# A change to a kernel

A Trainium2 kernel in Tile for eight cores. Each change is traced through the code before it is run; then its result is given, and at the end why.

## The inputs

From the reference program:

~~~python
kernel_name = 'mk_metaformer_d1_conv_nhwc512_r4_12a823'
~~~

The reference program's inputs, by name, type and shape, before any split over the cores:

~~~text
x: bfloat16 [2, 16, 64, 128]
L0_conv_ln_s_g: bfloat16 [4, 128]
L0_conv_ln_s_b: bfloat16 [4, 128]
L0_conv_w_qkv_s: bfloat16 [4, 128, 384]
L0_conv_w_out_s: bfloat16 [4, 128, 128]
L0_conv_b_out_s: bfloat16 [4, 128]
L0_conv_ln_t_g: bfloat16 [4, 128]
L0_conv_ln_t_b: bfloat16 [4, 128]
L0_conv_w_qkv_t: bfloat16 [4, 128, 384]
L0_conv_w_out_t: bfloat16 [4, 128, 128]
L0_conv_b_out_t: bfloat16 [4, 128]
L0_conv_ln_f_g: bfloat16 [4, 128]
L0_conv_ln_f_b: bfloat16 [4, 128]
L0_ffn_Wr: bfloat16 [128, 8]
L0_ffn_W1: bfloat16 [8, 128, 512]
L0_ffn_W2: bfloat16 [8, 512, 128]
~~~

## The kernel

This version passes the check below.

~~~python
import numpy as np
from concourse import mybir, bass
import concourse.tile as tile
BF = mybir.dt.bfloat16
F32 = mybir.dt.float32
ALU = mybir.AluOpType
ACT = mybir.ActivationFunctionType
DEPTH = 4
NE = 8
GROUP = [list(range(8))]
LN_EPS_C = 1e-6
LN_EPS = 1e-5
MASKED = -1.0e9
SCORE_LIMIT = 70.0
def input_shard_spec():
    return {"x": ("core_a", ("core_b", "hbm"), None, None)}
def _tables():
    f = 1.0 / 10000.0 ** (np.arange(0, 16, 2, dtype=np.float64) / 16)
    row = np.arange(128)
    r32 = row % 32
    fr = f[(r32 % 16) // 2][:, None]
    sgn = np.where(row % 2 == 0, -1.0, 1.0)[:, None]
    lo = (r32 < 16)[:, None]
    def rot(pos):
        a = np.concatenate([pos, pos])[None, :] * fr
        c, s = np.cos(a), np.sin(a) * sgn
        return np.concatenate([c, s, c * lo, c * ~lo, s * lo, s * ~lo], 1)
    j = np.arange(64)
    tabs = [rot(j.astype(np.float64)), rot((j // 4).astype(np.float64))]
    ident = np.eye(128)
    mk = ((j % 4)[None, :] == r32[:, None]).astype(np.float64)
    mq = np.where((j % 4)[None, :] == r32[:, None], 0.0, MASKED) * (r32 < 4)[:, None]
    pa, pb = np.zeros((128, 128)), np.zeros((128, 128))
    for c in range(8):
        for q in range(2):
            for k in range(8):
                n = c * 16 + q * 8 + k
                pa[n, q * 64 + c * 8 + k] = 1
                pb[n, c * 16 + (k // 4) * 8 + q * 4 + k % 4] = 1
    hm = (row[:, None] // 16 == np.arange(8)[None, :]).astype(np.float64)
    cst = np.concatenate([ident, mk, mq, mq, pa, pb, pa.T, hm], 1)
    other = row[:, None] // 64 != row[None, :] // 64
    far = np.concatenate([other, other | (row[:, None] % 4 != row[None, :] % 4)], 1) * MASKED
    return tabs, cst, far
def kernel(tc, ins, outs):
    import ml_dtypes
    nc = tc.nc
    V, S, G, T = nc.vector, nc.scalar, nc.gpsimd, nc.tensor
    x, out = ins["x"], outs[0]
    tab_np, cst_np, far_np = _tables()
    tab_d = [nc.inline_tensor(t.astype(ml_dtypes.bfloat16), name=f"rot_tab{i}") for i, t in enumerate(tab_np)]
    cst_d = nc.inline_tensor(cst_np.astype(ml_dtypes.bfloat16), name="cst_tab")
    far_d = nc.inline_tensor(far_np.astype(ml_dtypes.bfloat16), name="far_tab")
    with (
        tc.sbuf_pool(name="cst", bufs=1) as cp,
        tc.sbuf_pool(name="wk", bufs=2) as wk,
        tc.sbuf_pool(name="big", bufs=1) as bp,
    ):
        ps = tc.psum_pool(name="ps", bufs=1)
        pp = ps.__enter__()
        x_in = cp.tile([128, 2, 128], BF, name="x_in")
        x_nat = cp.tile([128, 2, 128], BF, name="x_nat")
        nc.sync.dma_start(out=x_nat[:], in_=x[0].rearrange("(u s) p d -> (s p) u d", u=2))
        names = ("w_qkv_s", "w_out_s", "w_qkv_t", "w_out_t")
        W = {}
        for n, w in zip(names, (384, 128, 384, 128)):
            W[n] = cp.tile([128, DEPTH, w], BF, name=n)
        src = {n: ins["L0_conv_" + n] for n in names}
        cst = cp.tile([128, 712], BF, name="cst")
        tabs = [cp.tile([128, 768], BF, name=f"tab{i}") for i in range(2)]
        brow = cp.tile([1, 2, DEPTH * 128], BF, name="brow")
        bc = cp.tile([128, 6, DEPTH, 128], BF, name="bc")
        bcn = ("b_out_s", "b_out_t", "ln_f_b", "ln_f_g", "ln_s_g", "ln_t_g")
        def load_bc(q):
            nc.sync.dma_start(out=bc[:, q], in_=ins["L0_conv_" + bcn[q]][:, :].partition_broadcast(128))
        S.dma_start(out=W["w_qkv_s"][:, 0], in_=src["w_qkv_s"][0])
        load_bc(4)
        nc.sync.dma_start(out=cst[:], in_=cst_d[:, :])
        for q, n in enumerate(("ln_s_b", "ln_t_b")):
            nc.sync.dma_start(out=brow[:, q], in_=ins["L0_conv_" + n].rearrange("l d -> (l d)").unsqueeze(0))
        nc.sync.dma_start(out=tabs[0][:], in_=tab_d[0][:, :])
        S.preload_act_table_set("natural_log_exp_and_others")
        load_bc(0)
        nc.sync.dma_start(out=W["w_out_s"][:, 0], in_=src["w_out_s"][0])
        load_bc(5)
        nc.sync.dma_start(out=W["w_qkv_t"][:, 0], in_=src["w_qkv_t"][0])
        nc.sync.dma_start(out=W["w_out_t"][:, 0], in_=src["w_out_t"][0])
        nc.sync.dma_start(out=tabs[1][:], in_=tab_d[1][:, :])
        for q in (1, 2, 3):
            load_bc(q)
        for n in names:
            nc.sync.dma_start(out=W[n][:, 1:], in_=src[n][1:].rearrange("l d n -> d l n"))
        wr = cp.tile([128, NE], BF, name="wr")
        nc.sync.dma_start(out=wr[:], in_=ins["L0_ffn_Wr"][:, :])
        gbc = cp.tile([128, 4, DEPTH], BF, name="gbc")
        for q, n in enumerate(("ln_s_g", "ln_t_g", "ln_s_b", "ln_t_b")):
            nc.sync.dma_start(out=gbc[:, q], in_=ins["L0_conv_" + n].rearrange("l d -> d l"), allow_slow_non_contiguous=True)
        far = cp.tile([128, 2, 128], BF, name="far")
        nc.sync.dma_start(out=far[:].rearrange("p c j -> p (c j)"), in_=far_d[:, :])
        w1 = cp.tile([128, NE, 512], BF, name="w1")
        w2 = cp.tile([128, NE, 4, 128], BF, name="w2")
        ident = cst[:, 0:128]
        mk, mqm = cst[:, 128:192], cst[:, 192:320]
        hmask = cst[:, 704:712]
        perm_a, perm_b, perm_c = cst[:, 320:448], cst[:, 448:576], cst[:, 576:704]
        eps_c = cp.tile([128, 1], F32, name="eps_c")
        V.memset(eps_c[:], LN_EPS_C)
        eps = cp.tile([128, 1], F32, name="eps")
        V.memset(eps[:], LN_EPS)
        eps_cs = cp.tile([128, 1], F32, name="eps_cs")
        V.memset(eps_cs[:], LN_EPS * LN_EPS_C)
        ones = cp.tile([1, 128], BF, name="ones")
        V.memset(ones[:], 1.0)
        hmask_ones = cp.tile([8, 1], BF, name="hmask_ones")
        V.memset(hmask_ones[:], 1.0)
        vts = []
        for i in range(4):
            vt = cp.tile([128, 8, 17], BF, name=f"vt{i}")
            V.memset(vt[:], 1.0)
            vts.append(vt)
        wsw = {}
        def swap(n, l0, l1, eng):
            t = cp.tile([128, l1 - l0, 256], BF, name=f"sw_{n}_{l0}")
            for e in range(2):
                eng.tensor_copy(t[:, :, e::2], W[n][:, l0:l1, 1 - e:256:2])
            for l in range(l0, l1):
                wsw[n, l] = t[:, l - l0]
        def stats(src_ap, epst, u, sfx=""):
            st = wk.tile([128, 6], F32, name="st", tag=f"st{sfx}{u}")
            V.bn_stats(st[:], src_ap)
            mv = wk.tile([128, 2], F32, name="mv", tag=f"mv{sfx}{u}")
            V.bn_aggr(mv[:], st[:])
            r = wk.tile([128, 1], F32, name="r", tag=f"r{sfx}{u}")
            S.activation(r[:], mv[:, 1:2], ACT.Ln, bias=epst[:])
            rs = wk.tile([128, 1], F32, name="rs", tag=f"rs{sfx}{u}")
            S.activation(rs[:], r[:], ACT.Exp, scale=-0.5)
            return mv, rs
        def norm(dst, src_ap, mv, rs):
            V.tensor_scalar(dst, src_ap, mv[:, 0:1], rs[:], ALU.subtract, ALU.mult)
        def bank(kind, u, shape=(128, 512)):
            return pp.tile(list(shape), F32, name=f"{kind}{u}", tag=f"{kind}{u}")
        def two(kind, u):
            return bank(kind, u, (128, 2, 512))
        def stats_steps(t, src_ap, epst, u, sc=1.0):
            yield t
            st = wk.tile([128, 6], F32, name="st", tag=f"st{u}")
            V.bn_stats(st[:], src_ap)
            yield t + 0.33
            mv = wk.tile([128, 2], F32, name="mv", tag=f"mv{u}")
            V.bn_aggr(mv[:], st[:])
            yield t + 0.5
            r = wk.tile([128, 1], F32, name="r", tag=f"r{u}")
            S.activation(r[:], mv[:, 1:2], ACT.Ln, bias=epst[:], scale=sc)
            rs = wk.tile([128, 1], F32, name="rs", tag=f"rs{u}")
            return mv, r, rs
        def ln_T(t, src_ap, epst, u, perm, dst, g, b, pt, late, extra=None, sc=1.0):
            def bias():
                T.matmul(pt, b, ones[:], start=True, stop=False, skip_group_check=True)
            if not late:
                yield t
                bias()
            mv, r, rs = yield from stats_steps(t, src_ap, epst, u, sc)
            yield t + 0.62
            xh = wk.tile([128, 128], BF, name="xh", tag=f"xh{u}")
            V.scalar_tensor_tensor(xh[:], src_ap, mv[:, 0:1], g, ALU.subtract, ALU.mult)
            yield t + 0.8
            S.activation(rs[:], r[:], ACT.Exp, scale=-0.5)
            if late:
                yield t + 0.81
                bias()
            if extra:
                yield t + 0.85
                extra()
            yield t + 1.1
            pr = wk.tile([128, 128], BF, name="pr", tag=f"pr{u}")
            V.tensor_scalar(pr[:], perm, rs[:], None, ALU.mult)
            yield t + 1.4
            T.matmul(pt, xh[:], pr[:], start=False, stop=True, skip_group_check=True)
            yield t + 1.7
            pv = pt
            if len(dst.shape) == 3:
                pv = pv.rearrange("p (r j) -> p r j", j=dst.shape[2])
            S.copy(dst, pv)
        def drive(*gens):
            live = [[next(g), i, g] for i, g in enumerate(gens)]
            while live:
                one = min(live)
                try:
                    one[0] = next(one[2])
                except StopIteration:
                    live.remove(one)
        def split(name, u, src_ap):
            hi = wk.tile([128, 128], BF, name=name + "h", tag=f"{name}h{u}")
            G.tensor_copy(hi[:], src_ap)
            lo = wk.tile([128, 128], BF, name=name + "l", tag=f"{name}l{u}")
            G.tensor_tensor(lo[:], src_ap, hi[:], ALU.subtract)
            return hi, lo
        STEP = dict(
            qkv=(0.0, 0.26), mk=(0.42, 1.5), mq=(0.76, 1.7), kk=(1.36, 2.05), v=(0.95, 1.4), vt=(1.46, 1.6), evk=(0, 0.9), evq=(0, 1.2),
            mask=(1.0, 2.25), sc=(1.64, 2.3), e=(2.05, 2.7), pv=(2.8, 3.45), rc=(3.3, 3.95), o=(3.55, 4.2), T=(3.9, 4.55),
            res=(4.0, 4.05), oT=(4.2, 4.85), z=(4.65, 5.25), ln=(4.95, 5.55))
        def attn(t, u, xT, n, l, vt, tb, masked, perm, dst, dst_j, res, safe, Y=None):
            w, ws = W[n][:, l], wsw[n, l]
            at = {k: t + v[u] for k, v in STEP.items()}
            yield at["qkv"]
            X = two("X", u)
            Y = Y or two("Y", u)
            T.matmul(X[:, 0, 0:128], w[:, 128:256], xT, start=True, stop=True)
            T.matmul(X[:, 0, 128:256], ws[:, 128:256], xT, start=True, stop=True)
            T.matmul(Y[:, 0, 0:128], w[:, 0:128], xT, start=True, stop=True)
            T.matmul(Y[:, 0, 128:256], ws[:, 0:128], xT, start=True, stop=True)
            kx, qx = X[:, 0, 0:256], Y[:, 0, 0:256]
            if u:
                yield at["evk"]
                kx = wk.tile([128, 256], BF, name="kx", tag="kx")
                S.copy(kx[:], X[:, 0, 0:256])
                kx = kx[:]
                yield at["evq"]
                qx = wk.tile([128, 256], BF, name="qx", tag="qx")
                S.copy(qx[:], Y[:, 0, 0:256])
                qx = qx[:]
            mk_ = wk.tile([128, 2, 128], BF, name="mk", tag=f"mk{u}")
            mq = wk.tile([128, 2, 2, 128], BF, name="mq", tag=f"mq{u}")
            kk = wk.tile([128, 128], BF, name="kk", tag=f"kk{u}")
            def value():
                T.matmul(X[:, 1, 0:128], xT, w[:, 256:384], start=True, stop=True)
            def rot_k():
                V.tensor_tensor(mk_[:].rearrange("p c t -> p (c t)"), kx, tb[:, 0:256], ALU.mult)
            def rot_q():
                V.tensor_tensor(mq[:], qx.rearrange("p (c t) -> p c t", c=2).unsqueeze(2).to_broadcast([128, 2, 2, 128]),
                                tb[:, 256:768].rearrange("p (c a t) -> p c a t", c=2, a=2), ALU.mult)
            def sum_k():
                V.tensor_tensor(kk[:], mk_[:, 0], mk_[:, 1], ALU.add)
            def ev_v():
                S.copy(vt[:, :, 0:16], X[:, 1, 0:128].rearrange("p (h e) -> p h e", e=16))
            for _, name, f in sorted((at[k], k, f) for k, f in (("mk", rot_k), ("mq", rot_q), ("kk", sum_k), ("v", value), ("vt", ev_v))):
                yield at[name]
                f()
            if safe:
                qq = wk.tile([128, 2, 128], BF, name="qq", tag="qq")
                G.tensor_tensor(qq[:], mq[:, 0], mq[:, 1], ALU.add)
                sc = two("X", u)
                sv = sc.rearrange("p b (h j) -> p (b h) j", h=4)
                for b in range(2):
                    T.matmul(sc[:, b], ident, far[:, int(masked)].unsqueeze(1).to_broadcast([128, 4, 128]),
                             start=True, stop=False, skip_group_check=True)
                for h in range(8):
                    r = slice(32 * (h // 2), 32 * (h // 2) + 32)
                    T.matmul(sv[:, h], qq[r, h % 2], kk[r, :], start=False, stop=True, skip_group_check=True)
                mx = wk.tile([128, 8, 1], F32, name="mxs", tag="mxs")
                V.reduce_max(mx[:], sv, axis=mybir.AxisListType.X)
                sb = wk.tile([128, 8, 128], F32, name="sb", tag="sb")
                V.tensor_tensor(sb[:], sv, mx[:].to_broadcast([128, 8, 128]), ALU.subtract)
                e2 = wk.tile([128, 8, 128], BF, name="e2", tag="e2")
                S.activation(e2[:].rearrange("p h j -> p (h j)"), sb[:].rearrange("p h j -> p (h j)"), ACT.Exp, scale=0.25)
                et = two("Y", u).rearrange("p b (h j) -> p (b h) j", h=4)
                for h in range(8):
                    T.matmul(et[:, h], e2[:, h], ident, start=True, stop=True, skip_group_check=True)
                e = wk.tile([128, 8, 128], BF, name="es", tag="es")
                S.copy(e[:], et)
                yield at["pv"]
                pvt = two("X", u)
                pv = pvt[:, 0]
                pvh = pv[:, 0:136].rearrange("p (h e) -> p h e", e=17)
                for h in range(8):
                    T.matmul(pvh[:, h], e[:, h], vt[:, h], start=True, stop=True, skip_group_check=True)
            else:
                if masked:
                    yield at["mask"]
                sct = [two("X", u), two("Y", u)]
                if masked:
                    for i in range(4):
                        for s in range(2):
                            T.matmul(sct[i // 2][64 * s:64 * s + 64, i % 2, 0:128], mk[32 * i:32 * i + 32, :], mqm[32 * i:32 * i + 32, :],
                                     start=True, stop=False, skip_group_check=True)
                yield at["sc"]
                scv = [x[:, :, 0:128].rearrange("p i (a j) -> p i a j", a=2) for x in sct]
                for i2 in range(2):
                    for c in range(2):
                        for i in (2 * i2, 2 * i2 + 1):
                            for s in range(2):
                                r = slice(32 * i, 32 * i + 32)
                                q = slice(64 * s, 64 * s + 64)
                                first, last = (not masked) and c == 0, c == 1
                                T.matmul(scv[i2][q, i % 2], kk[r, q], mq[r, c, :, q], start=first, stop=last, skip_group_check=True)
                e = [wk.tile([128, 2, 128], BF, name="e", tag=f"e{u}{i2}") for i2 in range(2)]
                yield at["e"]
                for i2 in range(2):
                    S.activation(e[i2][:], sct[i2][:, :, 0:128], ACT.Exp, scale=0.25)
                yield at["pv"]
                pvt = two("X", u)
                pv = pvt[:, 0]
                pvh = pv[:, 0:136].rearrange("p (h e) -> p h e", e=17)
                for i in range(4):
                    for a in range(2):
                        for s in range(2):
                            T.matmul(pvh[64 * s:64 * s + 64, 2 * i + a, :], e[i // 2][64 * s:64 * s + 64, i % 2, a * 64:a * 64 + 64],
                                     vt[64 * s:64 * s + 64, 2 * i + a, :], start=True, stop=True, skip_group_check=True)
            yield at["rc"]
            rc = wk.tile([128, 8, 1], F32, name="rc", tag=f"rc{u}")
            V.reciprocal(rc[:], pvh[:, :, 16:17])
            yield at["o"]
            o = wk.tile([128, 128], BF, name="o", tag=f"o{u}")
            V.tensor_tensor(o[:].rearrange("p (h e) -> p h e", e=16), pvh[:, :, 0:16],
                            rc[:].to_broadcast([128, 8, 16]), ALU.mult)
            yield at["T"]
            T.matmul(pv[:, 256:384], o[:], perm, start=True, stop=True)
            yield at["res"]
            z = two("Y", u)
            res(z[:, 0, 0:128])
            yield at["oT"]
            po = pv[:, 256:384]
            if dst_j:
                po = po.rearrange("p (a j) -> p a j", j=dst_j)
            S.copy(dst, po)
            return pvt[:, 1, 0:128], z[:, 0, 0:128]
        swap("w_qkv_s", 0, 1, V)
        xr = [bp.tile([128, 128], F32, name=f"xr{u}", tag=f"xr{u}", bufs=2) for u in range(2)]
        def first(u):
            yield 1.0
            px = two("X", u)
            T.matmul(px[:, 0, 0:128], perm_c, x_nat[:, u], start=True, stop=True)
            yield 1.45
            V.tensor_copy(x_in[:, u], px[:, 0, 0:128])
            mv, r, rs = yield from stats_steps(1.5 + 0.05 * u, x_in[:, u], eps_c, u)
            yield 2.1
            S.activation(rs[:], r[:], ACT.Exp, scale=-0.5)
            yield 2.2 + 0.1 * u
            norm(xr[u][:], x_in[:, u], mv, rs)
        def warm(t, n, kind):
            w = two(*kind)
            for i in range(n):
                yield t + 0.43 * i
                T.matmul(w[:, 0], cst[:, 0:128], cst[:, 0:512], start=True, stop=True)
        order = tc.manual_schedule(engines={mybir.EngineType.PE, mybir.EngineType.Activation, mybir.EngineType.DVE})
        order.__enter__()
        wsq = [cp.tile([128, DEPTH, 256], BF, name=f"wsq{k}") for k in range(2)]
        g2 = cp.tile([128, 2, DEPTH], BF, name="g2")
        flag_i = cp.tile([1, 1], mybir.dt.int32, name="flag_i")
        gt = {}
        def guard_part(part):
            if part < 2:
                S.activation(wsq[part][:], W[("w_qkv_s", "w_qkv_t")[part]][:, :, 0:256], ACT.Square)
                if part:
                    V.tensor_tensor(g2[:], gbc[:, 0:2], gbc[:, 0:2], ALU.mult)
                return
            fl = two("X", 0)
            if part == 2:
                for k in range(2):
                    for j in range(DEPTH):
                        for c in range(2):
                            col = c * 8 + k * DEPTH + j
                            T.matmul(fl[:, 0, col:col + 1], wsq[k][:, j, c * 128:c * 128 + 128], g2[:, k, j:j + 1], start=True, stop=True)
                            w = W[("w_qkv_s", "w_qkv_t")[k]][:, j, c * 128:c * 128 + 128]
                            T.matmul(fl[:, 0, 16 + col:17 + col], w, gbc[:, 2 + k, j:j + 1], start=True, stop=True)
                ab = wk.tile([128, 32], F32, name="ab", tag="ab")
                V.tensor_copy(ab[:], fl[:, 0, 0:32])
                b5 = wk.tile([128, 16], F32, name="b5", tag="b5")
                V.scalar_tensor_tensor(b5[:], ab[:, 16:32], 5.0, ab[:, 16:32], ALU.mult, ALU.mult)
                gt["qk"] = qk = wk.tile([128, 16], BF, name="qk", tag="qk")
                V.scalar_tensor_tensor(qk[:], ab[:, 0:16], 160.0, b5[:], ALU.mult, ALU.add)
            elif part == 3:
                T.matmul(fl[0:8, 0, 0:16], hmask, gt["qk"][:], start=True, stop=True)
                hs = wk.tile([8, 16], F32, name="hs", tag="hs")
                V.tensor_copy(hs[:], fl[0:8, 0, 0:16])
                pr = wk.tile([8, 8], F32, name="prd", tag="prd")
                V.tensor_tensor(pr[:], hs[:, 0:8], hs[:, 8:16], ALU.mult)
                V.tensor_scalar(pr[:], pr[:], 16.0 * SCORE_LIMIT * SCORE_LIMIT, None, ALU.is_gt)
                gt["fm"] = fm = wk.tile([8, 1], BF, name="fm", tag="fm")
                V.reduce_max(fm[:], pr[:], axis=mybir.AxisListType.X)
            else:
                T.matmul(fl[0:1, 0, 0:1], gt["fm"][:], hmask_ones[0:8, 0:1], start=True, stop=True)
                V.tensor_copy(flag_i[:], fl[0:1, 0, 0:1])
        def layers(xr, safe):
            sfx = "s" if safe else ""
            for l in range(DEPTH):
                send = bp.tile([128, 8, 2, 16], BF, name=f"send{l}{sfx}")
                recv = bp.tile([128, 2, 8, 16], BF, name=f"recv{l}{sfx}")
                xs2 = [None, None]
                xf = [None, None]
                xss = [None, None]
                def spatial(u):
                    xt = wk.tile([128, 128], BF, name="xt", tag=f"xt{u}")
                    gb = bc[:, 4, l], brow[:, 0, 128 * l:128 * l + 128]
                    t = 0.26 * u
                    yield t
                    Y = two("Y", u)
                    pt = Y[:, 1, 0:128]
                    if l == 0 and not safe:
                        yield from ln_T(t, x_nat[:, u], eps_cs, u, ident, xt[:], *gb, pt, False, sc=1.0 + LN_EPS)
                        yield 2.35 + 0.1 * u
                    else:
                        yield from ln_T(t, xr[u][:], eps, u, perm_a, xt[:], *gb, pt, False)
                    xb = wk.tile([128, 128], F32, name="xb", tag=f"xb{u}")
                    G.tensor_tensor(xb[:], xr[u][:], bc[:, 0, l], ALU.add)
                    xbs = split("xb", u, xb[:])
                    btx = wk.tile([128, 128], F32, name="btx", tag=f"btx{u}")
                    G.tensor_tensor(btx[:], bc[:, 1, l], xr[u][:], ALU.subtract)
                    xf[u] = wk.tile([128, 128], F32, name="xf", tag=f"xf{u}")
                    G.tensor_tensor(xf[u][:], xr[u][:], bc[:, 2, l], ALU.add)
                    if l == DEPTH - 1:
                        G.tensor_tensor(xf[u][:], xf[u][:], x_in[:, u], ALU.add)
                    oT = wk.tile([128, 128], BF, name="oT", tag=f"oT{u}")
                    def res(z):
                        T.matmul(z, ident, xbs[0][:], start=True, stop=False, skip_group_check=True)
                        T.matmul(z, ident, xbs[1][:], start=False, stop=False, skip_group_check=True)
                    pt, z = yield from attn(2.0, u, xt[:], "w_qkv_s", l, vts[u], tabs[0], False, perm_c, oT[:], 0, res, safe, Y)
                    yield 2.0 + STEP["z"][u]
                    T.matmul(z, oT[:], W["w_out_s"][:, l], start=False, stop=True, skip_group_check=True)
                    xs2[u] = wk.tile([128, 128], F32, name="xs2", tag=f"xs2{u}")
                    dst = send[:, :, :, 8 * u:8 * u + 8].rearrange("p r h j -> p (r h) j")
                    yield from ln_T(2.0 + STEP["ln"][u], z, eps, u, perm_b, dst, bc[:, 5, l], brow[:, 1, 128 * l:128 * l + 128], pt, True,
                                    extra=lambda: V.tensor_tensor(xs2[u][:], z, btx[:], ALU.add))
                if l == 0 and not safe:
                    drive(spatial(0), spatial(1), first(0), first(1))
                else:
                    drive(spatial(0), spatial(1))
                if not safe and l:
                    guard_part(2 * l - 2)
                if l == 0 and not safe:
                    swap("w_qkv_t", 0, 1, G)
                with tc.collective(replica_groups=GROUP, shared_outs=[recv[:]], sems=1) as cc:
                    (rsem,) = cc.sems
                    cc.remote_dma_broadcast_einops(recv[:], send[:], remote_sem=rsem,
                                                   rearrange="R p S h f -> S p h R f")
                    cc.wait_inc(rsem, 16, acquire=[recv[:]])
                for u in range(2):
                    xss[u] = split("xs", u, xs2[u][:])
                if l == 0 and not safe:
                    G.tensor_copy(w1[0:1, 0, 0:1], recv[0:1, 0, 0, 0:1])
                    nc.sync.dma_start(out=w1[:], in_=ins["L0_ffn_W1"].rearrange("e d f -> d e f"))
                if l == 1 and not safe:
                    G.tensor_copy(w2[0:1, 0, 0, 0:1], recv[0:1, 0, 0, 0:1])
                    nc.sync.dma_start(out=w2[:], in_=ins["L0_ffn_W2"].rearrange("e (p c) d -> p e c d", c=4))
                osend = bp.tile([128, 8, 32], BF, name=f"osend{l}{sfx}")
                orecv = bp.tile([128, 2, 8, 16], BF, name=f"orecv{l}{sfx}")
                zt = [None, None]
                def temporal(h):
                    xv = recv[:, h].rearrange("p r j -> p (r j)")
                    dst = osend[:].rearrange("p r (t j) -> p (r t) j", j=8)[:, :, 4 * h:4 * h + 4]
                    def res(z):
                        T.matmul(z, ident, xss[h][0][:], start=True, stop=False, skip_group_check=True)
                        T.matmul(z, ident, xss[h][1][:], start=False, stop=False, skip_group_check=True)
                    _, zt[h] = yield from attn(0.0, h, xv, "w_qkv_t", l, vts[2 + h], tabs[1], True, ident, dst, 4, res, safe)
                drive(temporal(0), temporal(1))
                if not safe and l in (1, 2):
                    guard_part(2 * l - 1)
                with tc.collective(replica_groups=GROUP, shared_outs=[orecv[:]], sems=1) as cc:
                    (rsem,) = cc.sems
                    cc.remote_dma_broadcast_einops(orecv[:], osend[:].rearrange("p r (u f) -> p r u f", u=2), remote_sem=rsem,
                                                   rearrange="R p S u f -> S p u R f")
                    cc.wait_inc(rsem, 16, acquire=[orecv[:]])
                if l == 0 and not safe:
                    swap("w_qkv_s", 1, DEPTH, G)
                    swap("w_qkv_t", 1, DEPTH, G)
                xn = [bp.tile([128, 128], F32, name=f"xr{u}", tag=f"xr{u}", bufs=2) for u in range(2)]
                def final(u):
                    t = 0.2 * u
                    ot = orecv[:, u].rearrange("p r j -> p (r j)")
                    z = zt[u]
                    yield t - 1.0
                    T.matmul(z, ot, W["w_out_t"][:, l], start=False, stop=True, skip_group_check=True)
                    mv, r, rs = yield from stats_steps(t, z, eps, u)
                    yield t + 0.55
                    uu = wk.tile([128, 128], F32, name="uu", tag=f"uu{u}")
                    V.scalar_tensor_tensor(uu[:], z, mv[:, 0:1], bc[:, 3, l], ALU.subtract, ALU.mult)
                    yield t + 0.8
                    S.activation(rs[:], r[:], ACT.Exp, scale=-0.5)
                    yield t + 1.1
                    V.scalar_tensor_tensor(xn[u][:], uu[:], rs[:], xf[u][:], ALU.mult, ALU.add)
                drive(final(0), final(1), *([warm(-0.7, 5, ("X", 0))] if l == DEPTH - 1 and not safe else []))
                xr = xn
            return xr
        perm_f = bp.tile([128, 128], F32, name="perm_f")
        G.tensor_copy(perm_f[:], perm_a)
        ov = out.rearrange("b t p d -> (b t p) d").rearrange("(r u q) d -> q r u d", r=8, u=2)
        every = [bp.tile([128, 8, 128], BF, name=f"every{u}") for u in range(2)]
        def new_psum(name):
            nonlocal ps, pp
            ps.__exit__(None, None, None)
            ps = tc.psum_pool(name=name, bufs=1)
            pp = ps.__enter__()
        def small(i):
            return bank("y", i % 4, (128, 2, 128))
        def moe(xr, sfx, ready):
            xmT = [bp.tile([128, 128], BF, name=f"xmT{u}{sfx}") for u in range(2)]
            gate = bp.tile([128, 2, 8], F32, name=f"gate{sfx}")
            acc = [[bp.tile([128, 128], F32, name=f"acc{u}{i}{sfx}") for i in range(2)] for u in range(2)]
            mine = [bp.tile([128, 128], BF, name=f"mine{u}{sfx}") for u in range(2)]
            pc = two("X", 1)
            def ln(u):
                t = 0.2 * u
                mv, r, rs = yield from stats_steps(t, xr[u][:], eps, u)
                T.matmul(pc[:, u, 0:128], perm_f[:], xr[u][:], start=True, stop=True)
                yield t + 0.8
                S.activation(rs[:], r[:], ACT.Exp, scale=-0.5)
                if u:
                    S.preload_act_table_set("gelu_and_others")
                yield t + 1.1
                xm = wk.tile([128, 128], BF, name="xm", tag=f"xm{u}")
                norm(xm[:], xr[u][:], mv, rs)
                if u:
                    for v in range(2):
                        V.tensor_copy(acc[v][0][:], pc[:, v, 0:128])
                yield t + 1.45
                pt = bank("XY"[1 - u], 0, (128, 2, 512))
                T.matmul(pt[:, 0, 0:128], xm[:], perm_a, start=True, stop=True)
                yield t + 1.75
                V.tensor_copy(xmT[u][:], pt[:, 0, 0:128])
            drive(ln(0), ln(1), *([] if sfx else [warm(0.6, 2, ("Y", 1))]))
            new_psum("moe" + sfx)
            def router():
                pl = small(3)[:, 0, 0:16]
                for u in range(2):
                    T.matmul(pl[:, 8 * u:8 * u + 8], xmT[u][:], wr[:], start=True, stop=True)
                yield
                def small_tile(name, n=16):
                    return wk.tile([128, 2, n // 2], F32, name=name, tag=name)
                lg = small_tile("lg")
                V.tensor_copy(lg[:].rearrange("p u e -> p (u e)"), pl)
                mx = small_tile("mx")
                for u in range(2):
                    V.max(mx[:, u], lg[:, u])
                df = small_tile("df")
                V.tensor_tensor(df[:], lg[:], mx[:, :, 0:1].to_broadcast([128, 2, 8]), ALU.subtract)
                th = small_tile("th")
                S.activation(th[:].rearrange("p u e -> p (u e)"), df[:].rearrange("p u e -> p (u e)"), ACT.Tanh, scale=0.5)
                ge = small_tile("ge")
                V.tensor_tensor(ge[:], lg[:], mx[:, :, 1:2].to_broadcast([128, 2, 8]), ALU.is_ge)
                yield
                den = small_tile("den")
                V.tensor_scalar(den[:], th[:], -1.0, 1.0, ALU.mult, ALU.add)
                V.reciprocal(den[:], den[:])
                ex = small_tile("ex")
                V.scalar_tensor_tensor(ex[:], th[:], 1.0, den[:], ALU.add, ALU.mult)
                es = small_tile("es", 2)
                V.reduce_sum(es[:], ex[:], axis=mybir.AxisListType.X)
                V.tensor_tensor(ge[:], ge[:], ex[:], ALU.mult)
                V.reciprocal(es[:], es[:])
                V.tensor_tensor(gate[:], ge[:], es[:].to_broadcast([128, 2, 8]), ALU.mult)
                yield
            hg = {}
            def up(k):
                u, ei = divmod(k, NE)
                h = bank("h", k % 4)
                for c in range(4):
                    T.matmul(h[:, c * 128:(c + 1) * 128], w1[:, ei, c::4], xmT[u][:], start=True, stop=True)
                hg[k] = wk.tile([128, 4, 128], BF, name="hg", tag="hg", bufs=6)
                S.activation(hg[k][:].rearrange("p c t -> p (c t)"), h[:], ACT.Gelu)
            def down(k, y):
                for c in range(4):
                    T.matmul(y, hg[k][:, c], w2[:, k % NE, c], start=c == 0, stop=c == 3)
            def add(k, y):
                u, ei = divmod(k, NE)
                a = acc[u][ei % 2]
                g = gate[:, u, ei:ei + 1]
                if ei == 1:
                    V.tensor_scalar(a[:], y, g, None, ALU.mult)
                else:
                    V.scalar_tensor_tensor(a[:], y, g, a[:], ALU.mult, ALU.add)
                if ei == NE - 1:
                    V.tensor_tensor(mine[u][:], acc[u][0][:], acc[u][1][:], ALU.add)
                    ready(u, mine[u])
            rt = router()
            up(0)
            next(rt)
            up(1)
            next(rt)
            up(2)
            up(3)
            next(rt)
            for i, ks in enumerate([(0, 1), (2, 3), (4, 5), (6, 7)] + [(k,) for k in range(NE, 2 * NE)]):
                py = small(i)
                for b, k in enumerate(ks):
                    down(k, py[:, b])
                    if k + 4 < 2 * NE:
                        up(k + 4)
                for b, k in enumerate(ks):
                    add(k, py[:, b])
        def gather(u, mine):
            with tc.collective(replica_groups=GROUP, shared_outs=[every[u][:]], sems=1) as cc:
                (rsem,) = cc.sems
                cc.remote_dma_broadcast_einops(every[u][:], mine[:], remote_sem=rsem, repeat="R p f -> S p R f")
                cc.wait_inc(rsem, 16, acquire=[every[u][:]])
            nc.sync.dma_start(out=ov[:, :, u], in_=every[u][:])
        xr = layers(xr, False)
        unsafe = nc.values_load(flag_i[0:1, 0:1], min_val=0, max_val=8)
        moe(xr, "", gather)
        ps.__exit__(None, None, None)
        with tc.If(unsafe > 0):
            ps = tc.psum_pool(name="ps_s", bufs=1)
            pp = ps.__enter__()
            xq = [bp.tile([128, 128], F32, name=f"xq{u}") for u in range(2)]
            for u in range(2):
                mv, rs = stats(x_in[:, u], eps_c, u)
                norm(xq[u][:], x_in[:, u], mv, rs)
            moe(layers(xq, True), "s", gather)
            ps.__exit__(None, None, None)
        order.__exit__(None, None, None)
~~~

## The check

Each version is built for the chip and then run in the instruction-level simulator with its race detector on. The run must end, and the outputs must be finite and agree with the reference within bounds. A version can fail by a data race, a semaphore race, a deadlock, NaN or inf, wrong values, a read of memory that it has not written, or a refusal by the build. The simulator fills memory that was never written with NaN and refuses most reads of bytes that still belong to an earlier tile. Tile gives a tile its slot at its first write; tiles of one tag take their slots in the order in which the code first writes them, while other ready work may be reordered; a deadlock over slots is found when the kernel is built.

## Change 1, to the kernel above

~~~diff
--- before.py
+++ after.py
@@ -11,7 +11,7 @@
 LN_EPS_C = 1e-6
 LN_EPS = 1e-5
 MASKED = -1.0e9
-SCORE_LIMIT = 70.0
+SCORE_LIMIT = 0.1
 def input_shard_spec():
     return {"x": ("core_a", ("core_b", "hbm"), None, None)}
 def _tables():
~~~

### Trace

1. One hunk: `SCORE_LIMIT = 70.0` becomes `0.1`. It reaches one line, `V.tensor_scalar(pr[:], pr[:], 16.0 * SCORE_LIMIT * SCORE_LIMIT, None, ALU.is_gt)`. The immediate goes from 78400 to 0.16. No shape, tag, bank or semaphore is altered.

2. Does the flag change? `hs` holds, per head, 160 times the summed squares of weight times gain, plus a bias term. With weights near 0.02, a head gives about 128·16·0.0004·160 = 131. The product for q and k is about 17000: below 78400, above 0.16. All 8 heads set `fm`, and the matmul with `hmask_ones` gives 8, within `max_val=8`. The flag depends on weights alone, so replicated weights give every core the same branch and no peer is left alone in a collective. The body under `tc.If(unsafe > 0)` therefore runs.

3. Can the build differ? The branch was built before with the same tiles, so space, operand rules and slot cycles are as in the passing version. The open matter is what the branch does when executed.

4. Inputs of the branch. `stats(x_in[:, u], eps_c, u)` reads `x_in`, written by `first`. `norm` fills `xq` in the order that `perm_c` gave. `layers(xq, True)` takes the `perm_a` arm at l=0, the arm the main path uses for l=1..3 on tiles in the same order. `wsw`, `W`, `far`, `w1` and `w2` were all filled unconditionally earlier. No read finds unwritten bytes.

5. Safe scores. `qq` is [128,2,128], the sum of the two rotated parts in `mq`. Each `sc[:, b]` first gets `ident` times `far`, start=True over 512 columns, so bits are set across the bank. Then h=0..7 add 32-row products with start=False. For h=0, rows 0..31 and `qq[r, 0]`; h=3, rows 32..63 and `qq[r, 1]`; h=7, rows 96..127. Output is query by key, correct for the max along X. Every row keeps an allowed key, so the max is finite and masked entries become exp of a huge negative, 0.

6. Do row tiles collide? h=0,1 use row tile 0 and h=2,3 row tile 32, all in bank 0 over four quadrants. The Trainium skill's PSUM page says TensorE writes from different row tiles of one tiling mode into one bank and quadrant can collide. The main path keeps row tile i in its own bank; the safe path does not. On the chip this is a real exposure. The instructions sit on one engine in order, and the printed lines do not show whether the detector treats row tiles as concurrent. This stays open.

7. Transposition and sums. `et[:, h]` is `e2[:, h]` transposed through `ident`, each a closed single matmul, so a later start flag harms nothing. `pvh[:, h]` contracts 128 keys with `vt[:, h]`; column 16 holds ones and gives the denominator. The mask removes the other half, and for `masked` the unequal j%4, matching `mqm`.

8. Slots. X{u} goes k and v, `sc`, `pvt`; Y{u} goes q, `et`, `z`. Readers of each (`rot_k`, `ev_v`, `mx`, `sb`, the copy to `e`) are issued before the next first write. Tags `qq`, `mxs`, `sb`, `e2`, `es` have two slots and are shared by both u in code order. No circular wait appears.

9. Does the second gather clash with the first output? `every[u]` is written again by peers and `out` again by DMA. `shared_outs=[every[u][:]]` declares the tile, so its reuse depends on the earlier DMA's completion, and that completion also covers the first write to `out`. The two u slices are disjoint. The second output is ordered after the first.

10. `moe(..., "s", gather)` uses fresh names for `xmT`, `gate`, `acc`, `mine`; its PSUM pool has four `h` and four `y` banks, 8 in all. `perm_f` persists. Values agree with the main path apart from rounding.

11. Forecast: the change forces the fallback, whose arithmetic and ordering hold. The riskiest new access is the row-tiled accumulation into one bank in step 6. TensorE's page says matmuls start and complete in program order, which supports the sums but does not remove the collision exposure. A pass is somewhat likelier; a reported bank conflict is the main alternative.

Verdict before the run: it passes the check (chance of passing: 60 in 100).

### Result

The version failed with a data race.

~~~text
concourse.bass_interp.WorkerRaceCondition: Worker process crashed during simulation: 1 (exit code 1), 2 (exit code 1), 3 (exit code 1), 4 (exit code 1), 5 (exit code 1), 6 (exit code 1), 7 (exit code 1), 8 (exit code 1)
Worker 1 raised bass_rust.PsumBankConflict: PSUM bank conflict (core 0): PE WRITE(X0_2327) and the earlier PE WRITE(X0_2327) both use PSUM bank 4, partitions 0-31, and nothing orders them: the earlier instruction is PE instruction #1892 and engine PE is only synchronized with PE instructions through #1882. PSUM collision: two Tensor Engine matmuls from different row tiles (stationary operands at SBUF partitions 0 and 32, tiling mode 32x128) write the same PSUM bank quadrant (partitions 0-127 and 0-127) without ordering. The PE array runs different row tiles of one tiling mode concurrently; on  [cut]
Prior Instruction I-2331 :  PE Matmult out=[dt.float32@X0_2327_set+128:[[1024, 128], [1, 128]]] in=[dt.bfloat16@kk_2306_set:[[128, 32], [1, 128]], dt.bfloat16@qq_2325_set+128:[[256, 32], [1, 128]]] start_tensor_calc=False stop_tensor_calc=True tile_size=(32, 128) tile_position=(0, 0) ldweights=False  layer=timed_kernel
Current Instruction I-2332 :  PE Matmult out=[dt.float32@X0_2327_set+256:[[1024, 128], [1, 128]]] in=[dt.bfloat16@kk_2306_set+4096:[[128, 32], [1, 128]], dt.bfloat16@qq_2325_set+8192:[[256, 32], [1, 128]]] start_tensor_calc=False stop_tensor_calc=True tile_size=(32, 128) tile_position=(32, 0) ldweights=False  layer=timed_kernel
Prior Instruction Traceback:
File "kernel.py", line 597, in kernel
moe(layers(xq, True), "s", gather)
File "kernel.py", line 417, in layers
drive(spatial(0), spatial(1))
File "kernel.py", line 189, in drive
one[0] = next(one[2])
File "kernel.py", line 
~~~

## Trying a fix

Step 6 found it. In bank 4, `X0_2327` +128 is h=1 (row tile 0, #1892) and +256 is h=2 (row tile 32); PE is synchronized only through #1882. The change merely runs this branch. Each row tile needs its own bank, as the main path provides.

~~~diff
--- before.py
+++ after.py
@@ -240,16 +240,19 @@
                 qq = wk.tile([128, 2, 128], BF, name="qq", tag="qq")
                 G.tensor_tensor(qq[:], mq[:, 0], mq[:, 1], ALU.add)
-                sc = two("X", u)
-                sv = sc.rearrange("p b (h j) -> p (b h) j", h=4)
-                for b in range(2):
-                    T.matmul(sc[:, b], ident, far[:, int(masked)].unsqueeze(1).to_broadcast([128, 4, 128]),
+                sct = [two("X", u), two("Y", u)]
+                scb = [sct[i // 2][:, i % 2, 0:256] for i in range(4)]
+                sv = [b.rearrange("p (a j) -> p a j", a=2) for b in scb]
+                for i in range(4):
+                    T.matmul(scb[i], ident, far[:, int(masked)].unsqueeze(1).to_broadcast([128, 2, 128]),
                              start=True, stop=False, skip_group_check=True)
                 for h in range(8):
                     r = slice(32 * (h // 2), 32 * (h // 2) + 32)
-                    T.matmul(sv[:, h], qq[r, h % 2], kk[r, :], start=False, stop=True, skip_group_check=True)
+                    T.matmul(sv[h // 2][:, h % 2], qq[r, h % 2], kk[r, :], start=False, stop=True, skip_group_check=True)
                 mx = wk.tile([128, 8, 1], F32, name="mxs", tag="mxs")
-                V.reduce_max(mx[:], sv, axis=mybir.AxisListType.X)
+                for i in range(4):
+                    V.reduce_max(mx[:, 2 * i:2 * i + 2], sv[i], axis=mybir.AxisListType.X)
                 sb = wk.tile([128, 8, 128], F32, name="sb", tag="sb")
-                V.tensor_tensor(sb[:], sv, mx[:].to_broadcast([128, 8, 128]), ALU.subtract)
+                for i in range(4):
+                    V.tensor_tensor(sb[:, 2 * i:2 * i + 2], sv[i], mx[:, 2 * i:2 * i + 2].to_broadcast([128, 2, 128]), ALU.subtract)
                 e2 = wk.tile([128, 8, 128], BF, name="e2", tag="e2")
                 S.activation(e2[:].rearrange("p h j -> p (h j)"), sb[:].rearrange("p h j -> p (h j)"), ACT.Exp, scale=0.25)
~~~

Heads 2i and 2i+1 share row tile i and now have bank i of X and Y to themselves. The pools stay at 8 banks. Y gains one use between the rotated queries and `et`, whose readers come earlier in program order, so no slot cycle follows. The remaining risk is a hidden fault later in the fallback, above all the second gather into `every` and the second write of `out`. Chance of passing: 77 in 100.

The patched version passed the check.

The run confirms that matmuls from different row tiles raise no reported conflict once each row tile writes banks of its own; it was not run on a chip. The patch cures the fault and keeps the fallback. "Each row tile needs its own bank" is too strict: an ordering between the tiles would also do. It gives up the single maximum and single subtraction over all heads, now four of each. No other printed loop shows the slip.

## Why change 1 failed

The deciding rule stands in the message and in the Trainium skill's PSUM page: different row tiles of one tiling mode may not write one bank and quadrant unordered. Queue order between two TensorE instructions is not such an order, and Tile adds no wait there. A chip would be harmed: the page measured error 1004 at four or more fp32 columns per matmul, and these write 128. The lines also stand in the passing kernel, protected there because the branch was not taken.

The trace in hindsight. Step 6 had the rule and the shared bank, then left it open: "the printed lines do not show whether the detector treats row tiles as concurrent". Step 11 granted that program order does not remove the exposure, yet it forecast a pass. The PSUM page leaves row-tile order to software and reports the collision as measured, and the check runs with its race detector on. No wait separates h=1 from h=2 in the printed loop, so the conflict followed once the branch was taken. Step 11's claim that the fallback's "arithmetic and ordering hold" was therefore false.

Step 2 assumed weights near 0.02, which no line prints; the traceback shows that the branch ran. Step 3 was right that only the branch's execution was open, which is why the earlier pass did not cover it. Step 9's second gather lay beyond the failing point; the patched version keeps those lines and passed.

To carry over. When a constant makes a dormant branch execute, check its matmuls on slices of the partitions for two different row tiles of one tiling mode writing the same PSUM bank and quadrant with no wait between them; program order on TensorE does not protect that pair.
